# A change to a kernel

A Trainium2 kernel in raw Bass. Each change is traced through the code before it is run; then its result is given, and at the end why.

## The inputs

From the reference program:

~~~python
kernel_name = 'mk_rec_standalone_d1_rec_r8_ea7a4e'
_drawn_inputs = setup_inputs
def setup_inputs(seed: int=0):
    np.random.seed(seed)
    _w = jnp.asarray
    def _rec_inputs():
        import jax
        import jax.numpy as jnp
        _rk = jax.random.key(seed)
        r_input = -0.000520686 + 1.00062 * jax.random.normal(jax.random.fold_in(_rk, 1), (512, 64, 16), jnp.float32)
        return r_input
    r_input = _rec_inputs()
    def _L0_rec_setup():
        import jax, jax.numpy as jnp
        import numpy as np
        BATCH, FIELDS, EMBED = (256, 64, 16)
        LAYERS = [128, 128, 128]
        key = jax.random.key(seed)
        ks = jax.random.split(key, 7)
        inp = {'input': jax.random.normal(ks[0], (BATCH, FIELDS, EMBED), dtype=jnp.float32)}
        in_ch = [FIELDS * FIELDS, FIELDS * LAYERS[0], FIELDS * LAYERS[1]]
        for i, (cin, cout) in enumerate(zip(in_ch, LAYERS)):
            scale = 1.0 / np.sqrt(cin)
            inp[f'W{i}'] = jax.random.uniform(ks[1 + 2 * i], (cout, cin), jnp.float32, -scale, scale)
            inp[f'b{i}'] = jax.random.uniform(ks[2 + 2 * i], (cout,), jnp.float32, -scale, scale)
        return inp
    _L0_rec_all = _L0_rec_setup()
    _L0_rec_in = {k: v for k, v in _L0_rec_all.items() if k in ('W0', 'b0', 'W1', 'b1', 'W2', 'b2')}
    del _L0_rec_all
    return {'r_input': r_input, 'L0_rec_W0': _L0_rec_in['W0'], 'L0_rec_b0': _L0_rec_in['b0'], 'L0_rec_W1': _L0_rec_in['W1'], 'L0_rec_b1': _L0_rec_in['b1'], 'L0_rec_W2': _L0_rec_in['W2'], 'L0_rec_b2': _L0_rec_in['b2']}
def setup_inputs(seed=0):
    import zlib
    import numpy as np
    out = dict(_drawn_inputs(seed))
    spreads = {}
    factors = {}
    for name, (base, spread) in spreads.items():
        noise = np.random.default_rng([zlib.crc32(name.encode()), seed]).standard_normal(out[name].shape)
        drawn = base * np.exp(spread * noise) if base else spread * noise
        out[name] = jnp.asarray(drawn.astype(out[name].dtype))
    for name, factor in factors.items():
        out[name] = (out[name] * factor).astype(out[name].dtype)
    return out
~~~

## The kernel

This version passes the check below.

~~~python
from contextlib import ExitStack
import concourse.bass as bass
from concourse import mybir
F32 = mybir.dt.float32
F32R = mybir.dt.float32r
ALU = mybir.AluOpType
ACT = mybir.ActivationFunctionType
AX = mybir.AxisListType
B, F, D = 512, 64, 16
O = 128
P = 128
L = 3
TILE_B = P // D
TILES = 4
GROUP = TILES * P
GROUP_B = TILES * TILE_B
GROUPS = B // GROUP_B
QUARTERS = 4
QG = GROUPS // QUARTERS
QB = B // QUARTERS
ZT = F // 4 + 1
ZLAST = F // 2
ZSLOTS = 11
CF = 4
CHUNK = CF * O
CHUNKS = F // CF
YB = 4
HELPED = (1, 4, 6, 9, 12, 14)
HN = len(HELPED)
SUMMED = tuple(c for c in range(CHUNKS) if c not in HELPED)
SN = CF * len(SUMMED)
POOL_STEPS = HN + 1
HSLOTS = 3
LAYER2_AT = 11
def zslot(t):
    return t % ZSLOTS
def zuses(slot):
    return len(range(slot, ZT, ZSLOTS))
def cin_kernel(nc, x, w0, b0, w1, b1, w2, b2, out):
    with ExitStack() as ctx:
        def sb(name, shape, dt=F32):
            return ctx.enter_context(nc.sbuf_tensor(name, shape, dt))
        def ps(name, shape):
            return ctx.enter_context(nc.psum_tensor(name, shape, F32))
        def sem(name):
            return ctx.enter_context(nc.semaphore(name))
        w1h = sb("w1h", [P, CHUNKS, CHUNK], F32R)
        w1l = sb("w1l", [P, CHUNKS, CHUNK], F32R)
        w2t = sb("w2t", [P, F, O])
        gram = sb("gram", [P, F, QB])
        w0s = sb("w0s", [P, ZT, O])
        z = sb("z", [P, ZSLOTS, GROUP])
        xg = sb("xg", [P, GROUP])
        x1h = sb("x1h", [P, GROUP], F32R)
        x1l = sb("x1l", [P, GROUP], F32R)
        x0t = sb("x0t", [P, TILES, F])
        bd = sb("bd", [P, TILES, F, TILE_B])
        acc = sb("acc", [P, 2, CF, O])
        prod = sb("prod", [P, HSLOTS, CF, O])
        pacc = sb("pacc", [P, CF, O])
        fold = sb("fold", [P, 2, O])
        x2 = sb("x2", [P, 2, O])
        ident = sb("ident", [P, P])
        own = sb("own", [P, TILE_B])
        b0c = sb("b0c", [P, 1])
        b2c = sb("b2c", [P, 1])
        b0d = sb("b0d", [P, 1])
        b2d = sb("b2d", [P, 1])
        b1r = sb("b1r", [P, O])
        sums0 = sb("sums0", [P, (GROUPS + 1) * GROUP_B])
        sums1 = sb("sums1", [P, B])
        sums2 = sb("sums2", [P, B])
        w1raw = w2t[:].rearrange("p f o -> p (f o)")
        w2raw = gram[:].rearrange("p f b -> p (f b)")
        w0raw = w2raw[:, 0:F * F]
        w0pair = w2raw[:, F * F:F * F + ZT * P]
        outs = bd[:].rearrange("p t f b -> p (t f b)")[:, 0:(B // P) * L * O].rearrange(
            "p (r n) -> p r n", r=B // P)
        y = [ps(f"y{i}", [P, CHUNK]) for i in range(YB)]
        l0 = ps("l0", [P, GROUP])
        gp = ps("gp", [P, F, TILE_B])
        xt = ps("xt", [P, TILES, F])
        s1 = ps("s1", [P, TILE_B])
        l2 = xt[:].rearrange("p t f -> p (t f)")[:, 0:QB]
        w0_loaded = sem("w0_loaded")
        w1_loaded = sem("w1_loaded")
        w2_loaded = sem("w2_loaded")
        bias_loaded = sem("bias_loaded")
        ones_set = sem("ones_set")
        consts_made = sem("consts_made")
        pair_made = sem("pair_made")
        bias_made = sem("bias_made")
        prep_made = sem("prep_made")
        w1h_made = sem("w1h_made")
        xg_loaded = sem("xg_loaded")
        b_loaded = [sem(f"b_loaded{i}") for i in range(ZSLOTS)]
        z_made = sem("z_made")
        z_used = sem("z_used")
        xt_made = sem("xt_made")
        x0t_made = sem("x0t_made")
        bd_made = sem("bd_made")
        x1h_made = sem("x1h_made")
        x1l_made = sem("x1l_made")
        l0_used = sem("l0_used")
        y_made = sem("y_made")
        y_used = [sem(f"y_used{i}") for i in range(YB)]
        acc_step = sem("acc_step")
        prod_made = sem("prod_made")
        pool_step = sem("pool_step")
        x2_made = sem("x2_made")
        gp_made = sem("gp_made")
        gp_used = sem("gp_used")
        l2_made = sem("l2_made")
        l2_used = sem("l2_used")
        sums_made = sem("sums_made")
        turned = sem("turned")
        outs_made = [sem("outs_made0"), sem("outs_made1")]
        stored = sem("stored")
        W0_STEPS = -(-ZT // 4)
        PREP = [("w0", r, r % YB) for r in range(W0_STEPS)]
        PREP += [("w1", c, c % YB) for c in range(CHUNKS)]
        PREP += [("w2", c, c % YB) for c in range(CHUNKS)]
        def uses(steps, bank):
            return sum(b == bank for _, _, b in steps)
        def z_rows(t):
            return P if t < ZT - 1 else ZLAST
        def tile_added(tile):
            return SN * tile + 2 * SN
        def x2_ready(tile):
            return tile + 3
        def layer2_ready(tile):
            return tile + 3
        def pool_at(tile, step):
            return POOL_STEPS * tile + (POOL_STEPS + 1 + step)
        block = ctx.enter_context(nc.Block())
        @block.sync
        def _(sp):
            def front(n, first):
                if first:
                    rows = x[0:GROUP_B]
                else:
                    rows = x[bass.ds((n % GROUPS) * GROUP_B, GROUP_B), :, :]
                    sp.wait_ge(z_made, ZT * n)
                    sp.wait_ge(xt_made, n)
                for half in range(2):
                    sp.dma_start(xg[half * F:(half + 1) * F, :].rearrange("f (b d) -> f b d", d=D),
                                 rows.rearrange("b f d -> f b d")).then_inc(xg_loaded, 16)
                sp.wait_ge(xg_loaded, 32 * n + 32)
                for t in range(ZT):
                    if t >= ZSLOTS:
                        sp.wait_ge(z_used, ZT * n + (t - ZSLOTS + 1))
                    elif t == 0 and not first:
                        sp.wait_ge(z_used, ZT * n)
                    shift, slot = 2 * t, zslot(t)
                    if t < ZT - 1:
                        for half in range(2):
                            sp.dma_start(z[half * F:(half + 1) * F, slot, :],
                                         xg[shift + half:shift + half + F, :]).then_inc(b_loaded[slot], 16)
                    else:
                        sp.dma_start(z[0:ZLAST, slot, :], xg[shift:shift + ZLAST, :]).then_inc(b_loaded[slot], 32)
            front(0, True)
            with sp.Fori(0, QUARTERS) as q:
                with sp.Fori(0, QG) as i:
                    front(q * QG + i + 1, False)
            for r in range(B // P):
                sp.wait_ge(outs_made[r % 2], r // 2 + 1)
                sp.dma_start(out[r * P:(r + 1) * P, :], outs[:, r, :]).then_inc(stored, 16)
            sp.wait_ge(stored, 16 * (B // P))
        @block.gpsimd
        def _(pool):
            pool.sem_inc(pool_step, POOL_STEPS + 1)
            pool.sem_inc(x2_made, 2)
            nc.gpsimd.memset(ident[:], 0.0)
            nc.gpsimd.memset(own[:], 1.0).then_inc(ones_set, 1)
            pool.wait_ge(ones_set, 1)
            nc.gpsimd.affine_select(out=ident[:], in_=ident[:], compare_op=ALU.not_equal, fill=1.0, base=0,
                                    pattern=[[-1, P]], channel_multiplier=1).then_inc(ones_set, 1)
            nc.gpsimd.affine_select(out=own[:], in_=own[:], compare_op=ALU.is_ge, fill=0.0, base=0,
                                    pattern=[[-D, TILE_B]], channel_multiplier=1).then_inc(ones_set, 1)
            pool.wait_ge(ones_set, 3)
            nc.gpsimd.affine_select(out=own[:], in_=own[:], compare_op=ALU.is_ge, fill=0.0, base=D - 1,
                                    pattern=[[D, TILE_B]], channel_multiplier=-1).then_inc(consts_made, 1)
            def product(n, t):
                slot, rows = zslot(t), z_rows(t)
                of_group = len(range(slot, ZT, ZSLOTS))
                pool.wait_ge(b_loaded[slot], 32 * (of_group * n + t // ZSLOTS + 1))
                nc.gpsimd.tensor_tensor(z[0:rows, slot, :], z[0:rows, slot, :], xg[0:rows, :],
                                        ALU.mult).then_inc(z_made, 1)
            def add_products(tile, h):
                pool.wait_ge(prod_made, HN * tile + (HN + h + 1))
                pool.wait_ge(pool_step, pool_at(tile, h - 1))
                if h == 1:
                    nc.gpsimd.tensor_tensor(pacc[:], prod[:, 0], prod[:, 1], ALU.add).then_inc(pool_step, 1)
                else:
                    nc.gpsimd.tensor_tensor(pacc[:], pacc[:], prod[:, h % HSLOTS], ALU.add).then_inc(pool_step, 1)
            def combine(tile, j):
                pool.wait_ge(acc_step, tile_added(tile))
                pool.wait_ge(pool_step, pool_at(tile, HN - 1))
                nc.gpsimd.tensor_tensor(pacc[:], pacc[:], acc[:, j % 2], ALU.add).then_inc(pool_step, 1)
                pool.wait_ge(pool_step, pool_at(tile, HN))
                nc.gpsimd.tensor_tensor(fold[:], pacc[:, 0:2], pacc[:, 2:4], ALU.add).then_inc(pool_step, 1)
                pool.wait_ge(pool_step, pool_at(tile, HN + 1))
                pool.wait_ge(gp_made, layer2_ready(tile - 2))
                nc.gpsimd.tensor_tensor(x2[:, j % 2], fold[:, 0], fold[:, 1], ALU.add).then_inc(x2_made, 1)
            for t in range(ZT):
                product(0, t)
            with pool.Fori(0, QUARTERS) as q:
                with pool.Fori(0, QG) as i:
                    n = q * QG + i
                    ahead = list(range(ZT))
                    for j in range(TILES):
                        tile = n * TILES + j
                        for h in range(1, HN):
                            add_products(tile, h)
                            if h in (2, 3, 4) and len(ahead) > ZT - ZSLOTS:
                                product(n + 1, ahead.pop(0))
                        combine(tile, j)
                    for t in ahead:
                        product(n + 1, t)
        @block.scalar
        def _(act):
            act.sem_inc(gp_used, 1)
            act.sem_inc(prod_made, HN)
            act.dma_start(w0raw, w0).then_inc(w0_loaded, 16)
            act.dma_start(b0c[:], b0.rearrange("(p a) -> p a", a=1)).then_inc(bias_loaded, 16)
            act.dma_start(b2c[:], b2.rearrange("(p a) -> p a", a=1)).then_inc(bias_loaded, 16)
            act.dma_start(b1r[:], b1.rearrange("(a o) -> a o", a=1).to_broadcast((P, O))).then_inc(bias_loaded, 16)
            act.dma_start(w1raw, w1).then_inc(w1_loaded, 16)
            def front(n):
                act.wait_ge(xt_made, n + 1)
                act.wait_ge(acc_step, tile_added(n * TILES - 1))
                act.wait_ge(prod_made, HN * TILES * n + HN)
                nc.scalar.copy(x0t[:], xt[:]).then_inc(x0t_made, 1)
                act.wait_ge(z_used, ZT * n + ZT)
                nc.scalar.activation(x1h[:], l0[:], ACT.Identity, bias=b0c[:, 0:1]).then_inc(x1h_made, 1)
            def layer2_out(tile, i, j):
                act.wait_ge(gp_made, layer2_ready(tile))
                nc.scalar.copy(gram[:, :, bass.ds(i * GROUP_B + j * TILE_B, TILE_B)], gp[:])
                nc.scalar.copy(sums1[:, bass.ds(tile * TILE_B, TILE_B)], s1[:]).then_inc(gp_used, 1)
            def multiply(tile, j, c):
                h = HELPED.index(c)
                act.wait_ge(y_made, CHUNKS * tile + c + 1)
                before = (h - HSLOTS) % HN
                act.wait_ge(pool_step, pool_at(tile, max(before, 1) - (POOL_STEPS if h < HSLOTS else 0)))
                for k in range(CF):
                    f = CF * c + k
                    last = nc.scalar.activation(prod[:, h % HSLOTS, k, :], y[c % YB][:, k * O:(k + 1) * O],
                                                ACT.Copy, scale=x0t[:, j, f:f + 1])
                last.then_inc(prod_made, 1)
            act.wait_ge(bias_loaded, 48)
            for k, (what, r, bank) in enumerate(PREP):
                if what == "w1" and r == 0:
                    act.dma_start(w2raw, w2).then_inc(w2_loaded, 16)
                    front(0)
                act.wait_ge(prep_made, k + 1)
                if what == "w0" and r < W0_STEPS - 1:
                    nc.scalar.copy(w0s[:, 4 * r:4 * r + 4, :], y[bank][:].rearrange("p (t o) -> p t o", o=O)) \
                        .then_inc(y_used[bank], 1)
                elif what == "w0":
                    nc.scalar.copy(w0s[0:ZLAST, ZT - 1, :], y[bank][0:ZLAST, 0:O]).then_inc(y_used[bank], 1)
                elif what == "w1":
                    nc.scalar.copy(w1h[:, r, :], y[bank][:]).then_inc(w1h_made, 1)
                else:
                    nc.scalar.copy(w2t[:, CF * r:CF * r + CF, :], y[bank][:].rearrange("p (f o) -> p f o", o=O)) \
                        .then_inc(y_used[bank], 1)
            act.wait_ge(bias_made, 1)
            with act.Fori(0, QUARTERS) as q:
                with act.Fori(0, QG) as i:
                    n = q * QG + i
                    act.wait_ge(x0t_made, n + 1)
                    for j in range(TILES):
                        tile = n * TILES + j
                        for c in range(CHUNKS):
                            if c in HELPED:
                                multiply(tile, j, c)
                            if c == LAYER2_AT and j > 0:
                                layer2_out(tile - 1, i, j - 1)
                    front(n + 1)
                    layer2_out(n * TILES + TILES - 1, i, TILES - 1)
                act.wait_ge(l2_made, q + 1)
                nc.scalar.activation(sums2[:, bass.ds(q * QB, QB)], l2, ACT.Identity,
                                     bias=b2d[:, 0:1]).then_inc(l2_used, 1)
            for r in range(0, B // P, 2):
                act.wait_ge(turned, r + 1)
                nc.scalar.copy(outs[:, r, :], y[r][:, 0:L * O]).then_inc(outs_made[0], 1)
        @block.vector
        def _(dve):
            dve.sem_inc(acc_step, SN)
            dve.wait_ge(w0_loaded, 16)
            for s in range(F // 2 + 1):
                to = s * F
                if s == 0:
                    nc.vector.tensor_copy(w0pair[:, 0:F], w0raw[:, 0:F * F:F + 1])
                    continue
                whole = F - s if s < F // 2 else ZLAST
                a = w0raw[:, s:s + (whole - 1) * (F + 1) + 1:F + 1]
                b = w0raw[:, s * F:s * F + (whole - 1) * (F + 1) + 1:F + 1]
                last = nc.vector.tensor_tensor(w0pair[:, to:to + whole], a, b, ALU.add)
                if s < F // 2:
                    r = F - s
                    a = w0raw[:, r * F:r * F + (s - 1) * (F + 1) + 1:F + 1]
                    b = w0raw[:, r:r + (s - 1) * (F + 1) + 1:F + 1]
                    last = nc.vector.tensor_tensor(w0pair[:, to + r:to + F], a, b, ALU.add)
            last.then_inc(pair_made, 1)
            dve.wait_ge(bias_loaded, 48)
            nc.vector.tensor_scalar(b0d[:], b0c[:], float(D), None, ALU.mult)
            nc.vector.tensor_scalar(b2d[:], b2c[:], float(D), None, ALU.mult).then_inc(bias_made, 1)
            def own_rows(n, j, first):
                if not first:
                    dve.wait_ge(gp_made, layer2_ready(n * TILES + (j - TILES)))
                shape = [P, F, TILE_B]
                nc.vector.tensor_tensor(bd[:, j], x0t[:, j, :].unsqueeze(2).to_broadcast(shape),
                                        own[:].unsqueeze(1).to_broadcast(shape), ALU.mult).then_inc(bd_made, 1)
            def front(n, first):
                dve.wait_ge(x0t_made, n + 1)
                for j in range(TILES - 1):
                    own_rows(n, j, first)
                dve.wait_ge(x1h_made, n + 1)
                nc.vector.scalar_tensor_tensor(out=x1l[:], in0=l0[:], scalar=b0c[:, 0:1], in1=x1h[:].bitcast(F32),
                                               op0=ALU.add, op1=ALU.subtract).then_inc(x1l_made, 1)
                to = sums0[:, 0:GROUP_B] if first else sums0[:, bass.ds(n * GROUP_B, GROUP_B)]
                nc.vector.tensor_reduce(to, l0[:].rearrange("p (b d) -> p b d", d=D), AX.X,
                                        ALU.add).then_inc(l0_used, 1)
                own_rows(n, TILES - 1, first)
            def add_fields(tile, j, c):
                m = SUMMED.index(c)
                if m == 0:
                    dve.wait_ge(x2_made, x2_ready(tile - 2))
                dve.wait_ge(y_made, CHUNKS * tile + c + 1)
                for k in range(CF):
                    f = CF * c + k
                    to, of = acc[:, j % 2, k, :], y[c % YB][:, k * O:(k + 1) * O]
                    if m > 0 and k % 2 == 0:
                        dve.wait_ge(acc_step, SN * tile + (SN + CF * (m - 1) + k + 2))
                    if m == 0 and k > 0:
                        ins = nc.vector.tensor_scalar(to, of, x0t[:, j, f:f + 1], None, ALU.mult)
                    else:
                        ins = nc.vector.scalar_tensor_tensor(out=to, in0=of, scalar=x0t[:, j, f:f + 1],
                                                             in1=b1r[:] if m == 0 else to,
                                                             op0=ALU.mult, op1=ALU.add)
                    ins.then_inc(acc_step, 1)
            dve.wait_ge(consts_made, 1)
            front(0, True)
            for k, (what, r, bank) in enumerate(PREP):
                if what == "w1":
                    dve.wait_ge(w1h_made, r + 1)
                    nc.vector.tensor_tensor(w1l[:, r, :], y[bank][:], w1h[:, r, :].bitcast(F32),
                                            ALU.subtract).then_inc(y_used[bank], 1)
            with dve.Fori(0, QUARTERS) as q:
                with dve.Fori(0, QG) as i:
                    n = q * QG + i
                    for j in range(TILES):
                        for c in SUMMED:
                            add_fields(n * TILES + j, j, c)
                    front(n + 1, False)
            dve.wait_ge(l0_used, GROUPS + 1)
            nc.vector.tensor_scalar(sums0[:, 0:B], sums0[:, 0:B], b0d[:, 0:1], None, ALU.add).then_inc(sums_made, 1)
            for r in range(1, B // P, 2):
                dve.wait_ge(turned, r + 1)
                nc.vector.tensor_copy(outs[:, r, :], y[r][:, 0:L * O]).then_inc(outs_made[1], 1)
        @block.tensor
        def _(pe):
            pe.sem_inc(gp_made, 2)
            def front(n, first):
                if not first:
                    pe.wait_ge(l0_used, n)
                for t in range(ZT):
                    rows = z_rows(t)
                    pe.wait_ge(z_made, ZT * n + t + 1)
                    nc.tensor.matmul(l0[:], w0s[0:rows, t, :], z[0:rows, zslot(t), :], start=(t == 0),
                                     stop=(t == ZT - 1)).then_inc(z_used, 1)
                    if t == 2:
                        for j in range(TILES):
                            last = nc.tensor.transpose(xt[:, j, :], xg[0:F, j * P:(j + 1) * P], ident[0:F, 0:F])
                        last.then_inc(xt_made, 1)
            def layer2(tile, j):
                pe.wait_ge(x2_made, x2_ready(tile))
                pe.wait_ge(bd_made, tile + 1)
                pe.wait_ge(gp_used, tile + 1)
                nc.tensor.matmul(gp[:].rearrange("p f b -> p (f b)"), x2[:, j % 2],
                                 bd[:, j].rearrange("p f b -> p (f b)"), start=True, stop=True)
                nc.tensor.matmul(s1[:], x2[:, j % 2], own[:], start=True, stop=True).then_inc(gp_made, 1)
            def chunk(tile, j, c):
                before, late = (c - YB) % CHUNKS, c < YB
                if before in HELPED:
                    value = HN * tile + (HN + HELPED.index(before) + 1) - (HN if late else 0)
                    pe.wait_ge(prod_made, value)
                else:
                    value = SN * tile + (SN + CF * SUMMED.index(before) + CF) - (SN if late else 0)
                    pe.wait_ge(acc_step, value)
                cols = slice(j * P, (j + 1) * P)
                nc.tensor.matmul(y[c % YB][:], x1h[:, cols], w1h[:, c, :], start=True, stop=False)
                nc.tensor.matmul(y[c % YB][:], x1h[:, cols], w1l[:, c, :], start=False, stop=False)
                nc.tensor.matmul(y[c % YB][:], x1l[:, cols], w1h[:, c, :], start=False, stop=True) \
                    .then_inc(y_made, 1)
            pe.wait_ge(consts_made, 1)
            for k, (what, r, bank) in enumerate(PREP):
                if (what, r) == ("w0", 0):
                    pe.wait_ge(pair_made, 1)
                if (what, r) == ("w1", 0):
                    for i in range(YB):
                        pe.wait_ge(y_used[i], uses(PREP[:k], i))
                    front(0, True)
                    pe.wait_ge(w1_loaded, 16)
                if (what, r) == ("w2", 0):
                    pe.wait_ge(w2_loaded, 16)
                if uses(PREP[:k], bank):
                    pe.wait_ge(y_used[bank], uses(PREP[:k], bank))
                if what == "w0":
                    for t in range(4 * r, min(4 * r + 4, ZT)):
                        rows = z_rows(t)
                        last = nc.tensor.transpose(y[bank][0:rows, (t % 4) * O:(t % 4 + 1) * O],
                                                   w0pair[:, t * P:t * P + rows], ident[:])
                else:
                    raw = (w1raw if what == "w1" else w2raw).rearrange("o (h f) -> o f h", f=F)
                    for k4 in range(CF):
                        last = nc.tensor.transpose(y[bank][:, k4 * O:(k4 + 1) * O], raw[:, CF * r + k4, :], ident[:])
                last.then_inc(prep_made, 1)
            for i in range(YB):
                pe.wait_ge(y_used[i], uses(PREP, i))
            with pe.Fori(0, QUARTERS) as q:
                with pe.Fori(0, QG) as i:
                    n = q * QG + i
                    pe.wait_ge(x1h_made, n + 1)
                    pe.wait_ge(x1l_made, n + 1)
                    for j in range(TILES):
                        for c in range(CHUNKS):
                            chunk(n * TILES + j, j, c)
                            if c == LAYER2_AT and j > 0:
                                layer2(n * TILES + j - 1, j - 1)
                    front(n + 1, False)
                    layer2(n * TILES + TILES - 1, TILES - 1)
                pe.wait_ge(gp_used, q * (QG * TILES) + QG * TILES + 1)
                pe.wait_ge(x0t_made, q * QG + QG + 1)
                for f in range(F):
                    last = nc.tensor.matmul(l2, w2t[:, f, :], gram[:, f, :], start=(f == 0), stop=(f == F - 1))
                last.then_inc(l2_made, 1)
            pe.wait_ge(sums_made, 1)
            pe.wait_ge(l2_used, QUARTERS)
            for r in range(B // P):
                for k, sums in enumerate((sums0, sums1, sums2)):
                    last = nc.tensor.transpose(y[r][:, k * O:(k + 1) * O], sums[:, r * P:(r + 1) * P], ident[:])
                last.then_inc(turned, 1)
_INS = ["r_input", "L0_rec_W0", "L0_rec_b0", "L0_rec_W1", "L0_rec_b1", "L0_rec_W2", "L0_rec_b2"]
_OUTS = [((B, L * O), "float32")]
def kernel(**inputs):
    import numpy as _np
    import concourse.bacc as _bacc
    from concourse import mybir as _mybir
    from concourse.bass_utils import run_bass_kernel_spmd as _run
    nc = _bacc.Bacc("TRN2", target_bir_lowering=False, num_devices=1)
    arrays, args = {}, []
    for name in _INS:
        a = _np.ascontiguousarray(inputs[name])
        arrays[f"in_{name}_dram"] = a
        args.append(nc.dram_tensor(f"in_{name}_dram", a.shape, _mybir.dt.from_np(a.dtype), kind="ExternalInput").ap())
    for i, (shape, dtype) in enumerate(_OUTS):
        dt = _mybir.dt.from_np(_np.dtype(dtype))
        args.append(nc.dram_tensor(f"out_{i}_dram", shape, dt, kind="ExternalOutput").ap())
    cin_kernel(nc, *args)
    r = _run(nc, [arrays], core_ids=[0])
    got = tuple(r.results[0][f"out_{i}_dram"] for i in range(len(_OUTS)))
    return got[0]
~~~

## The check

Each version is built for the chip and then run in the instruction-level simulator with its race detector on. The run must end, and the outputs must be finite and agree with the reference within bounds. A version can fail by a data race, a semaphore race, a deadlock, NaN or inf, wrong values, a read of memory that it has not written, or a refusal by the build. The simulator fills memory that was never written with NaN and refuses most reads of bytes that still belong to an earlier tile.

## Change 1, to the kernel above

~~~diff
--- before.py
+++ after.py
@@ -20,18 +20,24 @@
 QB = B // QUARTERS
 ZT = F // 4 + 1
 ZLAST = F // 2
-ZSLOTS = 11
+ZSLOTS = 8
 CF = 4
 CHUNK = CF * O
 CHUNKS = F // CF
 YB = 4
-HELPED = (1, 4, 6, 9, 12, 14)
+HELPED = (2, 6, 10, 14)
 HN = len(HELPED)
 SUMMED = tuple(c for c in range(CHUNKS) if c not in HELPED)
 SN = CF * len(SUMMED)
+HSLOTS = 2
 POOL_STEPS = HN + 1
-HSLOTS = 3
-LAYER2_AT = 11
+LAYER2_AT = 12
+QUARTER_AT = CHUNKS + 3
+AHEAD_AT = [10 + t * 44 // (ZT - 1) for t in range(ZT)]
+TURN_AT = 30
+SPLIT_AT = AHEAD_AT[-1] + 1
+W2_AT = 8
+PRODUCTS_IN = (5, 5, 5, 2)
 def zslot(t):
     return t % ZSLOTS
 def zuses(slot):
@@ -54,7 +60,7 @@
         x1h = sb("x1h", [P, GROUP], F32R)
         x1l = sb("x1l", [P, GROUP], F32R)
         x0t = sb("x0t", [P, TILES, F])
-        bd = sb("bd", [P, TILES, F, TILE_B])
+        bd = sb("bd", [P, 2, F, TILE_B])
         acc = sb("acc", [P, 2, CF, O])
         prod = sb("prod", [P, HSLOTS, CF, O])
         pacc = sb("pacc", [P, CF, O])
@@ -67,20 +73,20 @@
         b0d = sb("b0d", [P, 1])
         b2d = sb("b2d", [P, 1])
         b1r = sb("b1r", [P, O])
-        sums0 = sb("sums0", [P, (GROUPS + 1) * GROUP_B])
+        sums0 = sb("sums0", [P, B])
         sums1 = sb("sums1", [P, B])
-        sums2 = sb("sums2", [P, B])
+        sums2 = sb("sums2", [P, QB + B])
         w1raw = w2t[:].rearrange("p f o -> p (f o)")
         w2raw = gram[:].rearrange("p f b -> p (f b)")
         w0raw = w2raw[:, 0:F * F]
         w0pair = w2raw[:, F * F:F * F + ZT * P]
-        outs = bd[:].rearrange("p t f b -> p (t f b)")[:, 0:(B // P) * L * O].rearrange(
+        outs = z[:].rearrange("p t n -> p (t n)")[:, 0:(B // P) * L * O].rearrange(
             "p (r n) -> p r n", r=B // P)
         y = [ps(f"y{i}", [P, CHUNK]) for i in range(YB)]
         l0 = ps("l0", [P, GROUP])
-        gp = ps("gp", [P, F, TILE_B])
+        gp = ps("gp", [P, F * TILE_B])
         xt = ps("xt", [P, TILES, F])
-        s1 = ps("s1", [P, TILE_B])
+        s1 = ps("s1", [P, CHUNK])
         l2 = xt[:].rearrange("p t f -> p (t f)")[:, 0:QB]
         w0_loaded = sem("w0_loaded")
         w1_loaded = sem("w1_loaded")
@@ -92,6 +98,8 @@
         bias_made = sem("bias_made")
         prep_made = sem("prep_made")
         w1h_made = sem("w1h_made")
+        w2_turned = sem("w2_turned")
+        w2_kept = sem("w2_kept")
         xg_loaded = sem("xg_loaded")
         b_loaded = [sem(f"b_loaded{i}") for i in range(ZSLOTS)]
         z_made = sem("z_made")
@@ -119,7 +127,6 @@
         W0_STEPS = -(-ZT // 4)
         PREP = [("w0", r, r % YB) for r in range(W0_STEPS)]
         PREP += [("w1", c, c % YB) for c in range(CHUNKS)]
-        PREP += [("w2", c, c % YB) for c in range(CHUNKS)]
         def uses(steps, bank):
             return sum(b == bank for _, _, b in steps)
         def z_rows(t):
@@ -132,6 +139,14 @@
             return tile + 3
         def pool_at(tile, step):
             return POOL_STEPS * tile + (POOL_STEPS + 1 + step)
+        FIRST, LAST = slice(0, TILES - 1), slice(TILES - 1, TILES)
+        def columns(tiles):
+            return slice(tiles.start * P, tiles.stop * P)
+        def groups(engine, body):
+            body(0, "first")
+            with engine.Fori(1, GROUPS - 1) as n:
+                body(n, "inner")
+            body(GROUPS - 1, "last")
         block = ctx.enter_context(nc.Block())
         @block.sync
         def _(sp):
@@ -139,7 +154,7 @@
                 if first:
                     rows = x[0:GROUP_B]
                 else:
-                    rows = x[bass.ds((n % GROUPS) * GROUP_B, GROUP_B), :, :]
+                    rows = x[bass.ds(n * GROUP_B, GROUP_B), :, :]
                     sp.wait_ge(z_made, ZT * n)
                     sp.wait_ge(xt_made, n)
                 for half in range(2):
@@ -149,8 +164,8 @@
                 for t in range(ZT):
                     if t >= ZSLOTS:
                         sp.wait_ge(z_used, ZT * n + (t - ZSLOTS + 1))
-                    elif t == 0 and not first:
-                        sp.wait_ge(z_used, ZT * n)
+                    elif not first:
+                        sp.wait_ge(z_used, ZT * (n - 1) + (max(range(zslot(t), ZT, ZSLOTS)) + 1))
                     shift, slot = 2 * t, zslot(t)
                     if t < ZT - 1:
                         for half in range(2):
@@ -159,9 +174,8 @@
                     else:
                         sp.dma_start(z[0:ZLAST, slot, :], xg[shift:shift + ZLAST, :]).then_inc(b_loaded[slot], 32)
             front(0, True)
-            with sp.Fori(0, QUARTERS) as q:
-                with sp.Fori(0, QG) as i:
-                    front(q * QG + i + 1, False)
+            with sp.Fori(1, GROUPS) as n:
+                front(n, False)
             for r in range(B // P):
                 sp.wait_ge(outs_made[r % 2], r // 2 + 1)
                 sp.dma_start(out[r * P:(r + 1) * P, :], outs[:, r, :]).then_inc(stored, 16)
@@ -193,50 +207,96 @@
                     nc.gpsimd.tensor_tensor(pacc[:], prod[:, 0], prod[:, 1], ALU.add).then_inc(pool_step, 1)
                 else:
                     nc.gpsimd.tensor_tensor(pacc[:], pacc[:], prod[:, h % HSLOTS], ALU.add).then_inc(pool_step, 1)
-            def combine(tile, j):
+            def combine(tile, slot):
                 pool.wait_ge(acc_step, tile_added(tile))
                 pool.wait_ge(pool_step, pool_at(tile, HN - 1))
-                nc.gpsimd.tensor_tensor(pacc[:], pacc[:], acc[:, j % 2], ALU.add).then_inc(pool_step, 1)
+                nc.gpsimd.tensor_tensor(pacc[:], pacc[:], acc[:, slot], ALU.add).then_inc(pool_step, 1)
                 pool.wait_ge(pool_step, pool_at(tile, HN))
                 nc.gpsimd.tensor_tensor(fold[:], pacc[:, 0:2], pacc[:, 2:4], ALU.add).then_inc(pool_step, 1)
                 pool.wait_ge(pool_step, pool_at(tile, HN + 1))
                 pool.wait_ge(gp_made, layer2_ready(tile - 2))
-                nc.gpsimd.tensor_tensor(x2[:, j % 2], fold[:, 0], fold[:, 1], ALU.add).then_inc(x2_made, 1)
+                nc.gpsimd.tensor_tensor(x2[:, slot], fold[:, 0], fold[:, 1], ALU.add).then_inc(x2_made, 1)
+            def body(n, kind):
+                ahead = iter(range(ZT))
+                for j in range(TILES):
+                    tile = n * TILES + j
+                    mine = PRODUCTS_IN[j] if kind != "last" else 0
+                    for _ in range(min(mine, 2)):
+                        product(n + 1, next(ahead))
+                    if kind != "first" or j > 0:
+                        combine(tile - 1, (j - 1) % 2)
+                    for h in range(1, HN):
+                        if 2 + h <= mine:
+                            product(n + 1, next(ahead))
+                        add_products(tile, h)
             for t in range(ZT):
                 product(0, t)
-            with pool.Fori(0, QUARTERS) as q:
-                with pool.Fori(0, QG) as i:
-                    n = q * QG + i
-                    ahead = list(range(ZT))
-                    for j in range(TILES):
-                        tile = n * TILES + j
-                        for h in range(1, HN):
-                            add_products(tile, h)
-                            if h in (2, 3, 4) and len(ahead) > ZT - ZSLOTS:
-                                product(n + 1, ahead.pop(0))
-                        combine(tile, j)
-                    for t in ahead:
-                        product(n + 1, t)
+            groups(pool, body)
+            combine(GROUPS * TILES - 1, 1)
         @block.scalar
         def _(act):
             act.sem_inc(gp_used, 1)
             act.sem_inc(prod_made, HN)
+            def load(to, of, loaded):
+                part = F * O // 8
+                for k in range(8):
+                    act.dma_start(to[:, k * part:(k + 1) * part], of[:, k * part:(k + 1) * part]).then_inc(loaded, 16)
             act.dma_start(w0raw, w0).then_inc(w0_loaded, 16)
             act.dma_start(b0c[:], b0.rearrange("(p a) -> p a", a=1)).then_inc(bias_loaded, 16)
             act.dma_start(b2c[:], b2.rearrange("(p a) -> p a", a=1)).then_inc(bias_loaded, 16)
             act.dma_start(b1r[:], b1.rearrange("(a o) -> a o", a=1).to_broadcast((P, O))).then_inc(bias_loaded, 16)
-            act.dma_start(w1raw, w1).then_inc(w1_loaded, 16)
-            def front(n):
+            load(w1raw, w1, w1_loaded)
+            def fields(n, tiles, first):
                 act.wait_ge(xt_made, n + 1)
-                act.wait_ge(acc_step, tile_added(n * TILES - 1))
-                act.wait_ge(prod_made, HN * TILES * n + HN)
-                nc.scalar.copy(x0t[:], xt[:]).then_inc(x0t_made, 1)
-                act.wait_ge(z_used, ZT * n + ZT)
-                nc.scalar.activation(x1h[:], l0[:], ACT.Identity, bias=b0c[:, 0:1]).then_inc(x1h_made, 1)
-            def layer2_out(tile, i, j):
+                if not first:
+                    act.wait_ge(acc_step, tile_added((n - 1) * TILES + (tiles.stop - 1)))
+                    act.wait_ge(prod_made, HN * TILES * n - HN * TILES + HN * (tiles.stop + 1))
+                nc.scalar.copy(x0t[:, tiles, :], xt[:, tiles, :]).then_inc(x0t_made, 1)
+            def upper(n, tiles, first):
+                if tiles == FIRST:
+                    act.wait_ge(z_used, ZT * n + ZT)
+                else:
+                    act.wait_ge(x1l_made, 2 * n + 1)
+                    if not first:
+                        act.wait_ge(y_made, CHUNKS * TILES * n)
+                nc.scalar.activation(x1h[:, columns(tiles)], l0[:, columns(tiles)], ACT.Identity,
+                                     bias=b0c[:, 0:1]).then_inc(x1h_made, 1)
+            def layer2_out(tile, to):
                 act.wait_ge(gp_made, layer2_ready(tile))
-                nc.scalar.copy(gram[:, :, bass.ds(i * GROUP_B + j * TILE_B, TILE_B)], gp[:])
-                nc.scalar.copy(sums1[:, bass.ds(tile * TILE_B, TILE_B)], s1[:]).then_inc(gp_used, 1)
+                nc.scalar.copy(gram[:, :, bass.ds(to, TILE_B)], gp[:].rearrange("p (f b) -> p f b", f=F))
+                nc.scalar.copy(sums1[:, bass.ds(tile * TILE_B, TILE_B)], s1[:, 0:TILE_B]).then_inc(gp_used, 1)
+            def quarter_out(q):
+                act.wait_ge(l2_made, q)
+                nc.scalar.activation(sums2[:, bass.ds(q * QB, QB)], l2, ACT.Identity,
+                                     bias=b2d[:, 0:1]).then_inc(l2_used, 1)
+            def w2_out(c):
+                act.wait_ge(w2_turned, c + 1)
+                nc.scalar.copy(w2t[:, CF * c:CF * c + CF, :], (gp, s1)[c % 2][:].rearrange("p (f o) -> p f o", o=O)) \
+                    .then_inc(w2_kept, 1)
+            def body(n, kind):
+                act.wait_ge(x0t_made, 2 * n + 1)
+                for e in range(TILES * CHUNKS):
+                    j, c = divmod(e, CHUNKS)
+                    tile = n * TILES + j
+                    if e == 1 and kind != "first":
+                        upper(n, LAST, False)
+                    if e == 7 and kind != "first":
+                        fields(n, LAST, False)
+                    if e == CHUNKS * (TILES - 1):
+                        act.wait_ge(x0t_made, 2 * n + 2)
+                    if c in HELPED:
+                        multiply(tile, j, c)
+                    if kind == "first" and W2_AT <= e - 1 < W2_AT + CHUNKS:
+                        w2_out(e - 1 - W2_AT)
+                    if c == LAYER2_AT + 1 and (kind != "first" or j > 0):
+                        before = (n * TILES + (j - 1) + QG * TILES) % (QG * TILES) if kind != "first" else j - 1
+                        layer2_out(tile - 1, before * TILE_B)
+                    if e == QUARTER_AT + 1 and kind == "inner":
+                        with act.If_eq(act.to_reg(n % QG), 0):
+                            quarter_out(n // QG)
+                    if e == SPLIT_AT and kind != "last":
+                        upper(n + 1, FIRST, False)
+                        fields(n + 1, FIRST, False)
             def multiply(tile, j, c):
                 h = HELPED.index(c)
                 act.wait_ge(y_made, CHUNKS * tile + c + 1)
@@ -250,36 +310,22 @@
             act.wait_ge(bias_loaded, 48)
             for k, (what, r, bank) in enumerate(PREP):
                 if what == "w1" and r == 0:
-                    act.dma_start(w2raw, w2).then_inc(w2_loaded, 16)
-                    front(0)
+                    load(w2raw, w2, w2_loaded)
+                    for tiles in (FIRST, LAST):
+                        fields(0, tiles, True)
+                        upper(0, tiles, True)
                 act.wait_ge(prep_made, k + 1)
                 if what == "w0" and r < W0_STEPS - 1:
                     nc.scalar.copy(w0s[:, 4 * r:4 * r + 4, :], y[bank][:].rearrange("p (t o) -> p t o", o=O)) \
                         .then_inc(y_used[bank], 1)
                 elif what == "w0":
                     nc.scalar.copy(w0s[0:ZLAST, ZT - 1, :], y[bank][0:ZLAST, 0:O]).then_inc(y_used[bank], 1)
-                elif what == "w1":
+                else:
                     nc.scalar.copy(w1h[:, r, :], y[bank][:]).then_inc(w1h_made, 1)
-                else:
-                    nc.scalar.copy(w2t[:, CF * r:CF * r + CF, :], y[bank][:].rearrange("p (f o) -> p f o", o=O)) \
-                        .then_inc(y_used[bank], 1)
             act.wait_ge(bias_made, 1)
-            with act.Fori(0, QUARTERS) as q:
-                with act.Fori(0, QG) as i:
-                    n = q * QG + i
-                    act.wait_ge(x0t_made, n + 1)
-                    for j in range(TILES):
-                        tile = n * TILES + j
-                        for c in range(CHUNKS):
-                            if c in HELPED:
-                                multiply(tile, j, c)
-                            if c == LAYER2_AT and j > 0:
-                                layer2_out(tile - 1, i, j - 1)
-                    front(n + 1)
-                    layer2_out(n * TILES + TILES - 1, i, TILES - 1)
-                act.wait_ge(l2_made, q + 1)
-                nc.scalar.activation(sums2[:, bass.ds(q * QB, QB)], l2, ACT.Identity,
-                                     bias=b2d[:, 0:1]).then_inc(l2_used, 1)
+            groups(act, body)
+            layer2_out(GROUPS * TILES - 1, (QG * TILES - 1) * TILE_B)
+            quarter_out(QUARTERS)
             for r in range(0, B // P, 2):
                 act.wait_ge(turned, r + 1)
                 nc.scalar.copy(outs[:, r, :], y[r][:, 0:L * O]).then_inc(outs_made[0], 1)
@@ -305,23 +351,21 @@
             dve.wait_ge(bias_loaded, 48)
             nc.vector.tensor_scalar(b0d[:], b0c[:], float(D), None, ALU.mult)
             nc.vector.tensor_scalar(b2d[:], b2c[:], float(D), None, ALU.mult).then_inc(bias_made, 1)
-            def own_rows(n, j, first):
-                if not first:
-                    dve.wait_ge(gp_made, layer2_ready(n * TILES + (j - TILES)))
+            def own_rows(tile, j):
+                dve.wait_ge(gp_made, layer2_ready(tile - 2))
                 shape = [P, F, TILE_B]
-                nc.vector.tensor_tensor(bd[:, j], x0t[:, j, :].unsqueeze(2).to_broadcast(shape),
+                nc.vector.tensor_tensor(bd[:, j % 2], x0t[:, j, :].unsqueeze(2).to_broadcast(shape),
                                         own[:].unsqueeze(1).to_broadcast(shape), ALU.mult).then_inc(bd_made, 1)
-            def front(n, first):
-                dve.wait_ge(x0t_made, n + 1)
-                for j in range(TILES - 1):
-                    own_rows(n, j, first)
-                dve.wait_ge(x1h_made, n + 1)
-                nc.vector.scalar_tensor_tensor(out=x1l[:], in0=l0[:], scalar=b0c[:, 0:1], in1=x1h[:].bitcast(F32),
-                                               op0=ALU.add, op1=ALU.subtract).then_inc(x1l_made, 1)
-                to = sums0[:, 0:GROUP_B] if first else sums0[:, bass.ds(n * GROUP_B, GROUP_B)]
+            def lower(n, tiles):
+                dve.wait_ge(x1h_made, 2 * n + (1 if tiles == FIRST else 2))
+                cols = columns(tiles)
+                nc.vector.scalar_tensor_tensor(out=x1l[:, cols], in0=l0[:, cols], scalar=b0c[:, 0:1],
+                                               in1=x1h[:, cols].bitcast(F32), op0=ALU.add,
+                                               op1=ALU.subtract).then_inc(x1l_made, 1)
+            def sum_elements(n):
+                to = sums0[:, bass.ds(n * GROUP_B, GROUP_B)]
                 nc.vector.tensor_reduce(to, l0[:].rearrange("p (b d) -> p b d", d=D), AX.X,
                                         ALU.add).then_inc(l0_used, 1)
-                own_rows(n, TILES - 1, first)
             def add_fields(tile, j, c):
                 m = SUMMED.index(c)
                 if m == 0:
@@ -339,21 +383,32 @@
                                                              in1=b1r[:] if m == 0 else to,
                                                              op0=ALU.mult, op1=ALU.add)
                     ins.then_inc(acc_step, 1)
+            def body(n, kind):
+                dve.wait_ge(x0t_made, 2 * n + 1)
+                for e in range(TILES * CHUNKS):
+                    j, c = divmod(e, CHUNKS)
+                    if e == 2 and kind != "first":
+                        lower(n, LAST)
+                        sum_elements(n)
+                    if e == CHUNKS * (TILES - 1):
+                        dve.wait_ge(x0t_made, 2 * n + 2)
+                    if c in SUMMED:
+                        add_fields(n * TILES + j, j, c)
+                    if c == 5:
+                        own_rows(n * TILES + j, j)
+                    if e == SPLIT_AT and kind != "last":
+                        lower(n + 1, FIRST)
             dve.wait_ge(consts_made, 1)
-            front(0, True)
+            lower(0, FIRST)
+            lower(0, LAST)
+            sum_elements(0)
             for k, (what, r, bank) in enumerate(PREP):
                 if what == "w1":
                     dve.wait_ge(w1h_made, r + 1)
                     nc.vector.tensor_tensor(w1l[:, r, :], y[bank][:], w1h[:, r, :].bitcast(F32),
                                             ALU.subtract).then_inc(y_used[bank], 1)
-            with dve.Fori(0, QUARTERS) as q:
-                with dve.Fori(0, QG) as i:
-                    n = q * QG + i
-                    for j in range(TILES):
-                        for c in SUMMED:
-                            add_fields(n * TILES + j, j, c)
-                    front(n + 1, False)
-            dve.wait_ge(l0_used, GROUPS + 1)
+            groups(dve, body)
+            dve.wait_ge(l0_used, GROUPS)
             nc.vector.tensor_scalar(sums0[:, 0:B], sums0[:, 0:B], b0d[:, 0:1], None, ALU.add).then_inc(sums_made, 1)
             for r in range(1, B // P, 2):
                 dve.wait_ge(turned, r + 1)
@@ -361,25 +416,33 @@
         @block.tensor
         def _(pe):
             pe.sem_inc(gp_made, 2)
-            def front(n, first):
-                if not first:
-                    pe.wait_ge(l0_used, n)
-                for t in range(ZT):
-                    rows = z_rows(t)
-                    pe.wait_ge(z_made, ZT * n + t + 1)
-                    nc.tensor.matmul(l0[:], w0s[0:rows, t, :], z[0:rows, zslot(t), :], start=(t == 0),
-                                     stop=(t == ZT - 1)).then_inc(z_used, 1)
-                    if t == 2:
-                        for j in range(TILES):
-                            last = nc.tensor.transpose(xt[:, j, :], xg[0:F, j * P:(j + 1) * P], ident[0:F, 0:F])
-                        last.then_inc(xt_made, 1)
-            def layer2(tile, j):
+            def layer0(n, t):
+                rows = z_rows(t)
+                pe.wait_ge(z_made, ZT * n + t + 1)
+                nc.tensor.matmul(l0[:], w0s[0:rows, t, :], z[0:rows, zslot(t), :], start=(t == 0),
+                                 stop=(t == ZT - 1)).then_inc(z_used, 1)
+            def turn_fields():
+                for j in range(TILES):
+                    last = nc.tensor.transpose(xt[:, j, :], xg[0:F, j * P:(j + 1) * P], ident[0:F, 0:F])
+                last.then_inc(xt_made, 1)
+            def turn_w2(c):
+                if c >= 2:
+                    pe.wait_ge(w2_kept, c - 1)
+                for k in range(CF):
+                    last = nc.tensor.transpose((gp, s1)[c % 2][:, k * O:(k + 1) * O],
+                                               w2raw.rearrange("o (h f) -> o f h", f=F)[:, CF * c + k, :], ident[:])
+                last.then_inc(w2_turned, 1)
+            def quarter(q):
+                pe.wait_ge(gp_used, q * (QG * TILES) + 1)
+                for f in range(F):
+                    last = nc.tensor.matmul(l2, w2t[:, f, :], gram[:, f, :], start=(f == 0), stop=(f == F - 1))
+                last.then_inc(l2_made, 1)
+            def layer2(tile, slot):
                 pe.wait_ge(x2_made, x2_ready(tile))
                 pe.wait_ge(bd_made, tile + 1)
                 pe.wait_ge(gp_used, tile + 1)
-                nc.tensor.matmul(gp[:].rearrange("p f b -> p (f b)"), x2[:, j % 2],
-                                 bd[:, j].rearrange("p f b -> p (f b)"), start=True, stop=True)
-                nc.tensor.matmul(s1[:], x2[:, j % 2], own[:], start=True, stop=True).then_inc(gp_made, 1)
+                nc.tensor.matmul(gp[:], x2[:, slot], bd[:, slot].rearrange("p f b -> p (f b)"), start=True, stop=True)
+                nc.tensor.matmul(s1[:, 0:TILE_B], x2[:, slot], own[:], start=True, stop=True).then_inc(gp_made, 1)
             def chunk(tile, j, c):
                 before, late = (c - YB) % CHUNKS, c < YB
                 if before in HELPED:
@@ -400,10 +463,10 @@
                 if (what, r) == ("w1", 0):
                     for i in range(YB):
                         pe.wait_ge(y_used[i], uses(PREP[:k], i))
-                    front(0, True)
-                    pe.wait_ge(w1_loaded, 16)
-                if (what, r) == ("w2", 0):
-                    pe.wait_ge(w2_loaded, 16)
+                    for t in range(ZT):
+                        layer0(0, t)
+                    turn_fields()
+                    pe.wait_ge(w1_loaded, 16 * 8)
                 if uses(PREP[:k], bank):
                     pe.wait_ge(y_used[bank], uses(PREP[:k], bank))
                 if what == "w0":
@@ -412,33 +475,45 @@
                         last = nc.tensor.transpose(y[bank][0:rows, (t % 4) * O:(t % 4 + 1) * O],
                                                    w0pair[:, t * P:t * P + rows], ident[:])
                 else:
-                    raw = (w1raw if what == "w1" else w2raw).rearrange("o (h f) -> o f h", f=F)
+                    raw = w1raw.rearrange("o (h f) -> o f h", f=F)
                     for k4 in range(CF):
                         last = nc.tensor.transpose(y[bank][:, k4 * O:(k4 + 1) * O], raw[:, CF * r + k4, :], ident[:])
                 last.then_inc(prep_made, 1)
             for i in range(YB):
                 pe.wait_ge(y_used[i], uses(PREP, i))
-            with pe.Fori(0, QUARTERS) as q:
-                with pe.Fori(0, QG) as i:
-                    n = q * QG + i
-                    pe.wait_ge(x1h_made, n + 1)
-                    pe.wait_ge(x1l_made, n + 1)
-                    for j in range(TILES):
-                        for c in range(CHUNKS):
-                            chunk(n * TILES + j, j, c)
-                            if c == LAYER2_AT and j > 0:
-                                layer2(n * TILES + j - 1, j - 1)
-                    front(n + 1, False)
-                    layer2(n * TILES + TILES - 1, TILES - 1)
-                pe.wait_ge(gp_used, q * (QG * TILES) + QG * TILES + 1)
-                pe.wait_ge(x0t_made, q * QG + QG + 1)
-                for f in range(F):
-                    last = nc.tensor.matmul(l2, w2t[:, f, :], gram[:, f, :], start=(f == 0), stop=(f == F - 1))
-                last.then_inc(l2_made, 1)
+            def body(n, kind):
+                for e in range(TILES * CHUNKS):
+                    j, c = divmod(e, CHUNKS)
+                    tile = n * TILES + j
+                    if c == 0 and j in (0, TILES - 1):
+                        pe.wait_ge(x1h_made, 2 * n + (2 if j else 1))
+                        pe.wait_ge(x1l_made, 2 * n + (2 if j else 1))
+                    chunk(tile, j, c)
+                    if kind == "first" and W2_AT <= e < W2_AT + CHUNKS:
+                        if e == W2_AT:
+                            pe.wait_ge(w2_loaded, 16 * 8)
+                        turn_w2(e - W2_AT)
+                    if c == LAYER2_AT and (kind != "first" or j > 0):
+                        if kind == "first" and j == 1:
+                            pe.wait_ge(w2_kept, CHUNKS)
+                        layer2(tile - 1, (j - 1) % 2)
+                    if e == QUARTER_AT and kind == "inner":
+                        with pe.If_eq(pe.to_reg(n % QG), 0):
+                            quarter(n // QG)
+                    if kind != "last":
+                        if e == AHEAD_AT[0]:
+                            pe.wait_ge(l0_used, n + 1)
+                        if e in AHEAD_AT:
+                            layer0(n + 1, AHEAD_AT.index(e))
+                        if e == TURN_AT:
+                            turn_fields()
+            groups(pe, body)
+            layer2(GROUPS * TILES - 1, 1)
+            quarter(QUARTERS)
             pe.wait_ge(sums_made, 1)
             pe.wait_ge(l2_used, QUARTERS)
             for r in range(B // P):
-                for k, sums in enumerate((sums0, sums1, sums2)):
+                for k, sums in enumerate((sums0[:], sums1[:], sums2[:, QB:QB + B])):
                     last = nc.tensor.transpose(y[r][:, k * O:(k + 1) * O], sums[:, r * P:(r + 1) * P], ident[:])
                 last.then_inc(turned, 1)
 _INS = ["r_input", "L0_rec_W0", "L0_rec_b0", "L0_rec_W1", "L0_rec_b1", "L0_rec_W2", "L0_rec_b2"]
~~~

### Trace

1. Hunks in order.
 - Constants: ZSLOTS 8, HELPED (2,6,10,14), HSLOTS 2, and the event positions. Derived: HN=4, SN=48, POOL_STEPS=5, GROUPS=16, QG=4, QB=128.
 - Buffers: `bd` has 2 slots, `sums0` is B wide, `sums2` is QB+B, `outs` aliases `z`, and `gp` and `s1` become full banks.
 - Semaphores `w2_turned` and `w2_kept` are new, and w2 leaves PREP.
 - Sync: per-slot `z_used` waits and one loop.
 - Pool: `combine` is delayed by a tile and products are spread 5,5,5,2.
 - Scalar: split `fields`/`upper`, `w2_out`, conditional `quarter_out`.
 - Vector: split `lower`, `sum_elements`, `own_rows` at c=5.
 - Tensor: `layer0`, `turn_fields`, `turn_w2`, `quarter` are interleaved with the chunks.

2. Space. `z` falls to 16384 bytes per partition, `bd` to 4096 and `prod` to 4096. `sums2` grows by 512 bytes, so SBUF shrinks. PSUM holds four `y`, `l0`, `gp`, `xt` and `s1`, which is eight tensors of at most 2 KiB and eight banks.

3. Pool counters. `pool_at(tile, step)` is 5·tile+6+step and the counter starts at 6. Tile 0: the adds wait 6, 7, 8 and reach 9; `combine(0)` waits 9, 10, 11 and leaves 11. Tile 1 begins at `pool_at(1,0)`=11, so `pacc` is not rewritten before the fold has read it.

4. Could `prod` with two slots be overwritten? h=0 waits for step 2 of the previous tile, the add that read slot 0; h=1 waits for step 3. h=2 gives `max(before, 1)`=1, the add that reads both slots, and h=3 also waits for step 1. Each overwrite follows its reader.

5. Chunk waits. For c=2 the predecessor is 14: tile 0 gives 4+4−4=4, met by `act.sem_inc(prod_made, HN)`. For c=0 the predecessor is 12, SUMMED index 9: 48+40−48=40, below the initial 48. All helped chunks fall in bank y2, so Scalar and Vector read different banks.

6. The z ring. Slot 0 carries t=0,8,16 and the others carry two tiles; `product` computes `of_group` the same way. For group n, t=0 waits z_used 17n (last user t=16) and t=1 waits 17(n−1)+10 (t=9). t=8 waits for this group's matmul 0. No two loads of one slot are in flight for different tiles, so 32-step thresholds are unambiguous.

7. Do the interleaved products deadlock? AHEAD_AT is 10,12,15,18,21,23,26,29,32,34,37,40,43,45,48,51,54. Tile j=0 makes t=0..4, j=1 5..9, j=2 10..14, j=3 15,16. PE at e=21 needs t=4, which sits after add 2 of j=0 and so needs chunk 10. At e=34, t=9 needs add 2 of j=1, chunk 26. At e=48, t=14 needs add 2 of j=2, chunk 42. At e=54, t=16 needs matmul 8, issued at e=32. Every dependency points to an earlier chunk.

8. xg reuse. Sync reloads for group n after z_made 17n and xt_made n. The products waited for the z loads that read xg, and `turn_fields` has finished. At e=30 PE has passed z_made for t=7 of group n+1, hence after xg_loaded.

9. Split l0. `upper(n+1, FIRST)` at e=55 waits z_used 17(n+1)+17. TensorE matmuls complete in program order, the Trainium skill states, so chunks of tiles 0..2 no longer read those x1h columns. `lower` FIRST waits x1h_made 2(n+1)+1. In the next body `upper` LAST waits x1l_made 2n+1 and y_made 64n, then `lower` LAST waits 2n+2 and `sum_elements` releases l0. Scalar and Vector alternate on the l0 bank, and PE's e=10 waits `l0_used` n+1. In the prologue the same alternation holds at counts 1 and 2.

10. x0t overwrite. FIRST for n+1 waits tile_added(4n+2) and prod_made 16n+16, exactly the count after tile 4n+2. `own_rows` for j≤2 was issued earlier on Vector. LAST waits tile 4n−1 and prod_made 16n+4, also exact. Vector waits 2n+2 before j=3.

11. The removed `x0t_made` wait before the l2 matmuls raises the question whether PE overwrites xt before Scalar reads it. Scalar reads LAST at e=7. PE's chunk 14 waits for helped chunk 10, which Scalar issues after e=7; ScalarE is strict FIFO by the Trainium skill. The quarter at e=19 follows. Scalar reads l2 at e=20, while PE's chunk 30 waits for Scalar's product of e=26, so `turn_fields` at e=30 follows that read.

12. Quarters. At n=4, `pe.wait_ge(gp_used, q * (QG * TILES) + 1)` is 17; tile 15 leaves gp_used at 17, from `layer2_out` at e=13 with column (16−1+16)%16=15. Tile 16's gram write follows layer2 at e=28, after the quarter on PE. n=8 and 12 give q=2,3, and `quarter(QUARTERS)` finishes with 4. sums2 is written from column 128 and read from `QB:QB + B`; the unused first 128 columns are never read.

13. w2. gram receives w2 after every w0 transpose reported prep_made. PE waits 16·8 at e=8, all eight loads. `turn_w2(c)` waits kept c−1, so the bank's older content (c−2) is copied. At e=10 it needs the copy at Scalar's e=9, which needs nothing later. `w2t` still holds raw w1 until Scalar has passed the last prep_made. PE waits w2_kept 16 before the first layer2 at e=28, which also protects gram's w2 and both banks.

14. Layer 2 ring. `own_rows(tile)` waits tile+1, meaning layer2(tile−2) has finished with that bd slot; the initial 2 covers tiles 0 and 1. x2 uses the same bound. acc is released by x2_made tile+1. Tile 63 is combined in slot 1 after the loops. PE's layer2(tile−1) at c=12 needs Pool's combine at the start of the tile, which needs only finished work, so no cycle appears.

15. End. `outs` covers z slots 0 to 2. `turned` comes from PE after all its z reads, and PE waited `sums_made` and `l2_used` 4, so y, sums1 and sums2 are complete. sums0 holds 16·32=512 columns, all written.

16. Operands keep legal engines: Pool touches SBUF only, and DMA never touches PSUM. `multiply` is defined before `groups(act, body)` runs. The conditional and loop calls have the same predicate on both engines; whether the builder has a complaint about `If_eq` cannot be read from the lines.

17. No fault was followed to a failure. The riskiest access is the xt bank shared by `fields`, `quarter` and `turn_fields` without a direct wait; the `prod_made` wait in `chunk` closes it. The forecast is a pass, with remaining doubt in builder handling of the conditional blocks.

Verdict before the run: it passes the check (chance of passing: 83 in 100).

### Result

The version passed the check.

## Why change 1 passed

A near version failed with a data race:

~~~text
PsumBankConflict: PSUM bank conflict (core 0): DVE READ(l0) and the earlier Activation READ(l0) both use PSUM bank 4, partitions 0-31, and nothing orders them: the earlier instruction is Activation instruction #29 and engine DVE is only synchronized with Activation instructions through #27.
Prior Instruction I-725 : ACT Activation out=[dt.float32r@x1h_set+384:[[512, 128], [1, 128]]] in=[dt.float32@l0_set+384:[[512, 128], [1, 128]], dt.float32@b0c_set:[[1, 128], [1, 1]], 1, 0] func=ActivationFunctionType.Identity  update:S[x1h_made]++1
[cut]
~~~

From that version to this one:

~~~diff
--- before.py
+++ after.py
@@ -256,6 +256,8 @@
                 if tiles == FIRST:
                     act.wait_ge(z_used, ZT * n + ZT)
-                elif not first:
-                    act.wait_ge(y_made, CHUNKS * TILES * n)
+                else:
+                    act.wait_ge(x1l_made, 2 * n + 1)
+                    if not first:
+                        act.wait_ge(y_made, CHUNKS * TILES * n)
                 nc.scalar.activation(x1h[:, columns(tiles)], l0[:, columns(tiles)], ACT.Identity,
                                      bias=b0c[:, 0:1]).then_inc(x1h_made, 1)
~~~

The easiest place to break is `l0`, whose one PSUM bank both Scalar (`upper`) and Vector (`lower`) now read in two column ranges. The rule that decides it is in the Trainium skill and in the message: two engines may not read one bank and quadrant unordered, even at disjoint columns.

The line that keeps it right is `act.wait_ge(x1l_made, 2 * n + 1)`. In the prologue Scalar issues FIRST, then LAST. Without that wait, LAST needs nothing from Vector, while `lower(0, FIRST)` waits only for x1h_made 1. With it, LAST waits for x1l_made 1, and `lower(0, LAST)` then waits for x1h_made 2, so the reads alternate.

The near version had only the `elif not first` wait on `y_made`, so its prologue LAST waited for nothing. Its message fits: the earlier read writes `x1h_set+384`, the LAST columns, and Vector is synchronized with Scalar only through #27, likely the FIRST activation. The prologue as the place is an inference. In later groups the `y_made` wait of 64n covers chunk 63, whose acc_step wait on chunk 59 follows `lower` at e=55 on Vector; there the pair was already ordered (not run separately).

On a chip. No chip run of this version is shown, and a pass in the simulator leaves that open.

The trace in hindsight. The forecast was right. Step 9 decided it: it quotes the x1l_made wait of 2n+1 and extends it, "In the prologue the same alternation holds at counts 1 and 2", which is exactly what the near version lacked.

One side remark is false. Step 1 says "`gp` and `s1` become full banks"; `gp` held F * TILE_B = 64 × 8 = 512 fp32 before, already 2 KiB, and only `s1` grows, from 8 to 512 columns.

Step 17 ranks the xt bank as riskiest; its closing chain through chunk 30 and the product at e=26 recounts correctly, but the near run broke at `l0`. The recounted values of steps 3 to 15 hold. The pass settles the builder doubt about `If_eq` in steps 16 and 17.

To carry over. When one whole-tile PSUM evacuation is split into column ranges read by Scalar and Vector, check that the two engines' reads of that bank are ordered in both directions, the first group included, where waits guarded by `not first` are absent.
